# A change to a kernel

A Trainium2 kernel in raw Bass. Each change is traced through the code before it is run; then its result is given, and at the end why.

## The inputs

The reference program's inputs, by name, type and shape:

~~~text
L0_attn_x: float32 [16, 1024, 256]
L0_attn_q_w: float32 [256, 256]
L0_attn_q_b: float32 [256]
L0_attn_k_w: float32 [256, 256]
L0_attn_k_b: float32 [256]
L0_attn_v_w: float32 [256, 256]
L0_attn_v_b: float32 [256]
L0_attn_o_w: float32 [256, 256]
L0_attn_o_b: float32 [256]
L0_ffn_w_gate: float32 [704, 256]
L0_ffn_w_up: float32 [704, 256]
L0_ffn_w_down: float32 [256, 704]
L0_c: float32 [16, 256]
L0_wmod: float32 [256, 1536]
~~~

## The kernel

This version passes the check below. Parts that the changes do not touch are left out, as marked.

~~~python
import itertools
import math
from contextlib import ExitStack
import concourse.bass as bass
from concourse import mybir
ALU = mybir.AluOpType
ACT = mybir.ActivationFunctionType
AX = mybir.AxisListType
F32 = mybir.dt.float32
BF16 = mybir.dt.bfloat16
I32 = mybir.dt.int32
U32 = mybir.dt.uint32
P = 128
BANK = 512
B, S, D = 16, 1024, 256
H, HD = 16, 16
G = 4
NG = H // G
T = S // P
C = D // P
FF = 704
FH = FF // 2
GU = 2 * FF // P
FC = -(-FF // P)
BLOCK = 16
EPS = 1e-5
SPLIT = 6 * HD
KS = SPLIT + 6
KT = KS + 3
Q_PARTS = (0, 0, 0, 1, 1, 2)
K_PARTS = (0, 1, 2, 0, 1, 0)
VW = HD + 1
MASKED = -3.0e38
MAGIC = 1.5 * 2.0 ** 22
BELOW = 1.0 - 2.0 ** -24
RSQRT_GUESS = float(0x5F3759DF)
UNITS = (("q", 0), ("k", 0), ("q", 1), ("k", 1))
PART_SLOT = (0, 1, 2, 0)
P_SLOTS = 3
NPAIR = T // 2
STEPS = [(kt, c) for kt in range(T) for c in range(2) if c == 1 or kt < T // 2]
NS = len(STEPS)
TILES = [(0, 0, 4), (1, 0, 4), (2, 0, 2), (2, 2, 2), (3, 0, 2), (3, 2, 2)] + [(qt, h, 1) for qt in range(4, T) for h in range(G)]
NT = len(TILES)
DIAGONAL = [s for s, (kt, c) in enumerate(STEPS) if c == kt // (T // 2)]
def together(s):
    return max(1, BANK // span(s)[1]) if span(s)[1] in (P, 2 * P) else 1
def jobs_of(s):
    return G // together(s)
def tile_pitch(heads, w):
    return BANK if heads == 2 else w
def span(s):
    kt, c = STEPS[s]
    q0 = max(kt * P, c * BANK)
    return q0, (c + 1) * BANK - q0
def cols(w):
    return max(0.42e-3 * w, 0.1)
class Plan:
    RINGS = {"A": ("PE", "ACT"), "D": ("PE", "DVE"), "Q": ("DVE", "POOL")}
    BANKS, AHEAD = 6, {"A": 4, "D": 2, "Q": 2}
    def __init__(self):
        self.jobs, self.order = {}, {e: [] for e in ("PE", "ACT", "DVE", "POOL", "SP")}
        self.bank, self.before = {}, {}
    def add(self, engine, event, cost, due, *after, lag=0.06, ring=None, takes=None, lock=None, banks=0):
        self.jobs[engine, event] = (cost, due, [a for a in after if a], lag, ring, takes, lock, banks)
    def settle(self):
        jobs, done, free = self.jobs, {}, {e: 0.0 for e in self.order}
# ... lines 68 to 80 left out
        def place(banks):
            found = None
            for n in range(0, self.BANKS, banks):
                mine = range(n, n + banks)
                if any(owner[k] and owner[k] not in done for k in mine):
                    continue
                t = max(done[owner[k]] if owner[k] else 0.0 for k in mine)
                pair = owner[n ^ 1]
                rank = (t, banks == 1 and not (pair and pair not in done), n)
                if found is None or rank < found:
                    found = rank
            return found
# ... lines 93 to 144 left out
        self.done = done
        self.rings = filled
        return self
def plan():
    p = Plan()
    L = 240.0
    def pe(event, cost, due, *after, ring, on, takes_cost, then=(), lock=None, banks=1):
        p.add("PE", event, cost, due, *after, lag=0.22, ring=ring, lock=lock, banks=banks)
        p.add(on, event, takes_cost, due, ("PE", event), *then, takes=ring)
    def projections(b, at):
# ... lines 155 to 168 left out
        for u in range(4):
            for hf in range(2):
                due = at + (0.12 + 0.12 * u) * L
                pe(("U", b, u, hf), 1.75, due, ("ACT", ("TR", b, 0, hf)), ("ACT", ("TR", b, 1, hf)), last, ring="A", on="ACT",
                   takes_cost=0.7, then=(("POOL", ("SPL", b, u - 2)),) if u >= 2 else ())
                last = ("PE", ("U", b, u, hf))
            free = [("SP", ("MOVE", b, 0, g)) for g in (0, 1)] if u == 3 else \
                [("SP", ("MOVE", b - 1, (3, 1, 2)[u], g)) for g in ((2, 3), (0, 1), (2, 3))[u]]
            p.add("POOL", ("SPL", b, u), 6.5, due, ("ACT", ("U", b, u, 0)), ("ACT", ("U", b, u, 1)),
                  ("POOL", ("SPL", b, u - 1)) if u else ("POOL", ("SPL", b - 1, 3)), *free)
        for u, g in ((0, 0), (1, 0), (0, 1), (1, 1), (2, 2), (3, 2), (2, 3), (3, 3)):
            p.add("SP", ("MOVE", b, u, g), 3.9, at + (g + 1) * L / NG, ("POOL", ("SPL", b, u)),
                  ("PE", ("T", b - 1, g, NS - 1, jobs_of(NS - 1) - 1)), ("SP", ("TOP", b - 1, g + 1)) if g + 1 < NG else None, lag=6.0)
        for v in range(2):
            pe(("V", b, v), 3.5, at + L, ("ACT", ("TR", b, 0, 1)), ("ACT", ("TR", b, 1, 1)),
               ("ACT", ("T", b - 1, NG - 1, NS - 1, jobs_of(NS - 1) - 1)), ("PE", ("V", b, 0)) if v else None, ring="D", on="DVE",
               takes_cost=1.75, banks=2, then=(("PE", ("PV", b - 1, NG - 1, NS - 1)),))
    def maxima(b, at):
        n, last = 0, ("PE", ("S", b - 1, NG - 1, NT - 1))
        for g in range(NG):
            for j, (qt, _, heads) in enumerate(TILES):
                w = (qt + 1) * P
                due = at + L * n / (NG * sum(h * (q + 1) * P for q, _, h in TILES)) - 20.0
                pe(("S", b, g, j), 0.65 if qt == 0 else heads * (cols(w) + 0.11) if w <= BANK else cols(BANK) + cols(w - BANK), due, last,
                   *((("SP", ("MOVE", b, u, g)) for u in (2 * (g // 2), 2 * (g // 2) + 1)) if j == 0 else ()),
                   ring="D", on="DVE", takes_cost=(0.2 if w <= BANK else 0.33) + 1.042e-3 * w * heads, banks=-(-heads * tile_pitch(heads, w) // BANK),
                   then=(("DVE", ("SM", b, g - 1) if g else ("SM", b - 1, NG - 1)),) if j == 0 else ())
                last = ("PE", ("S", b, g, j))
                n += heads * w
            old = ("MT", b, g - 1) if g else ("MT", b - 1, NG - 1)
            p.add("DVE", ("SM", b, g), 1.5, due, ("DVE", ("S", b, g, NT - 1)), ("DVE", old))
            older = ("TOP", b, g - 2) if g >= 2 else ("TOP", b - 1, g + 2)
            pe(("MT", b, g), 0.1, due, ("DVE", ("SM", b, g)), ring="D", on="DVE", takes_cost=0.27, then=(("SP", older),))
            p.add("SP", ("TOP", b, g), 0.8, due - 30.0, ("DVE", ("MT", b, g)), lag=4.0)
    def attention(b, at):
        n, last = 0, ("PE", ("T", b - 1, NG - 1, NS - 1, jobs_of(NS - 1) - 1))
        for g in range(NG):
            for s in range(NS):
                w = span(s)[1]
                heads = together(s)
                for i in range(jobs_of(s)):
                    due = at + L * n / (NG * NS * G)
                    old = b * NG * NS + n // G - P_SLOTS
                    pe(("T", b, g, s, i), 0.63 if heads == G else heads * (cols(w) + (0.1 if s in DIAGONAL else 0.0)) + 0.01, due, last,
                       ("SP", ("TOP", b, g)) if (s, i) == (0, 0) else None, ring="A", on="ACT",
                       takes_cost=0.17 + 0.833e-3 * w * heads,
                       then=(("PE", ("PV", old // (NG * NS), old // NS % NG, old % NS)),) if i == 0 else ())
                    last = ("PE", ("T", b, g, s, i))
                    n += heads
                p.add("PE", ("PV", b, g, s), 1.9e-3 * w + 0.03, due + 3, ("ACT", ("T", b, g, s, jobs_of(s) - 1)),
                      ("PE", ("PV", b, g, s - 1)) if s else None, ("ACT", ("CO", b, g - 1) if g else ("CO", b - 1, NG - 1)) if s == 0 else None,
                      ("DVE", ("V", b, 1)) if (g, s) == (0, 0) else None,
                      ("PE", ("ON", b, g - 1) if g else ("ON", b - 1, NG - 1)) if s == NS - 1 else None, lag=0.22)
            p.add("ACT", ("CO", b, g), 1.2, due, ("PE", ("PV", b, g, NS - 1)))
            pe(("ON", b, g), 1.2, due + 6, ("ACT", ("CO", b, g)), ("PE", ("OT", b - 1, C - 1, 1)), ring="D", on="DVE",
               takes_cost=1.15, banks=2, then=(("DVE", ("ON", b, g - 1)),) if g else ())
    def residual(b, at):
        p.add("SP", ("GROW", b), 0.7, at, ("POOL", ("WG", b - 1)), lag=3.0)
        p.add("POOL", ("OB", b), 0.75, at + 10.0, ("SP", ("GROW", b)), ("POOL", ("FOLD", b - 1, NPAIR - 1)))
        p.add("POOL", ("WG", b), 1.3, at + 12.0, ("POOL", ("OB", b)), ("PE", ("O", b - 1, NPAIR - 1)))
        p.add("SP", ("FROW", b), 0.7, at + L, ("POOL", ("RES", b - 1, T - 1)), lag=3.0)
        for r in range(NPAIR):
            p.add("SP", ("XIN", b, r), 0.7, at + L * (r + 2) / NPAIR, ("SP", ("OUT", b - 1, r)), lag=3.0)
            p.add("POOL", ("FOLD", b, r), 1.3, at + L * (r + 2) / NPAIR, ("SP", ("XIN", b, r)), ("POOL", ("OB", b)),
                  ("POOL", ("FOLD", b, r - 1)) if r else None)
    def feed_forward(b, at):
        for c in range(C):
            for hf in range(2):
                pe(("OT", b, c, hf), 0.55, at + 1.0, ("DVE", ("ON", b, NG - 1)), ("PE", ("V", b + 1, 1)), ring="A", on="ACT",
                   takes_cost=0.59)
        for r in range(NPAIR):
            pe(("O", b, r), 1.75, at + 2.0 + r, ("ACT", ("OT", b, 0, r // 2)), ("ACT", ("OT", b, 1, r // 2)), ("POOL", ("WG", b)),
               ring="D", on="DVE", takes_cost=2.0, then=(("POOL", ("FOLD", b, r)), ("DVE", ("LN", b - 1, NPAIR - 1))))
        p.add("DVE", ("LR", b), 2.4, at + 6.0, *(("DVE", ("O", b, r)) for r in range(NPAIR)))
        first, every = at + 0.06 * L, 0.235 * L
        for r in range(NPAIR):
            due = first + r * every
            pair = lambda n: (b, r + n) if r + n >= 0 else (b - 1, r + n + NPAIR)
            tile = lambda t: (b, t) if t >= 0 else (b - 1, t + T)
            p.add("DVE", ("LN", b, r), 2.6, due, ("DVE", ("LR", b)), ("SP", ("FROW", b)), ("PE", ("XT", *pair(-2))),
                  ("DVE", ("HQ", *tile(2 * r - 3))))
            p.add("DVE", ("XR", b, r), 1.35, due + 2, ("DVE", ("LN", b, r)), ("DVE", ("XQ", *pair(-1))))
            p.add("DVE", ("XQ", b, r), 2.75, due + 4, ("DVE", ("XR", b, r)), ring="Q")
            p.add("POOL", ("XQ", b, r), 2.6, due + 6, ("DVE", ("XQ", b, r)), takes="Q")
            pe(("XT", b, r), 0.55, due + 8, ("POOL", ("XQ", b, r)), ("PE", ("UP", *tile(2 * r - 3))),
               ring="A", on="ACT", takes_cost=0.59)
            for t in (2 * r, 2 * r + 1):
                late = due + 10 + 0.5 * every * (t % 2)
                for k in range(2):
                    pe(("GA", b, t, k), 1.2, due + 10 + k, ("ACT", ("XT", b, r)), ("PE", ("HT", *tile(2 * r - 1), 1)),
                       ("PE", ("GA", b, t, 0)) if k else (("PE", ("GA", b, t - 1, 1)) if t % 2 else None),
                       ring="A", on="ACT", takes_cost=1.8 if 2 * (t % 2) + k in (0, 3) else 0.5,
                       lock=((b, r), t % 2 == 1 and k == 1))
                pe(("UP", b, t), 2.4, late + 2, ("PE", ("GA", b, t, 1)), ("PE", ("UP", *tile(t - 1))), ring="D", on="DVE",
                   takes_cost=0.95, banks=2, then=(("ACT", ("GA", b, t, 1)),))
                p.add("DVE", ("HR", b, t), 1.75, late + 4, ("DVE", ("UP", b, t)), ("DVE", ("HQ", *tile(t - 1))))
                p.add("DVE", ("HQ", b, t), 3.15, late + 6, ("DVE", ("HR", b, t)), ring="Q")
                p.add("POOL", ("HQ", b, t), 3.4, late + 8, ("DVE", ("HQ", b, t)), takes="Q")
                for k in range(2):
                    pe(("HT", b, t, k), 0.55 if k == 0 else 0.3, late + 12, ("POOL", ("HQ", b, t)),
                       ("PE", ("HT", b, t, 0)) if k else None, ("PE", ("DN", *tile(t - 2))), ring="A", on="ACT",
                       takes_cost=0.59 if k == 0 else 0.38)
                pe(("DN", b, t), 2.75, late + 14, ("ACT", ("HT", b, t, 1)), ("PE", ("DN", *tile(t - 1))), ring="D", on="DVE",
                   takes_cost=0.47, then=(("POOL", ("RES", *tile(t - 2))),))
                p.add("POOL", ("RES", b, t), 0.8, late + 16, ("DVE", ("DN", b, t)), ("POOL", ("RES", *tile(t - 1))))
            p.add("SP", ("OUT", b, r), 0.7, due + every, ("POOL", ("RES", b, 2 * r + 1)), lag=3.5)
    for b in range(B):
        projections(b, (b - 1) * L)
        maxima(b, b * L - L / NG)
        attention(b, b * L)
        residual(b, b * L)
        feed_forward(b, (b + 1) * L)
    return p.settle()
SETUP = ([("CT",)] + [("MM", n) for n in range(3)] + [("MC",)]
         + [("WT", n) for n in range(-(-GU // 2))] + [("WD", m, k) for m in range(C) for k in range(2)])
SETUP_A = [e for e in SETUP if e[0] in ("CT", "MC", "WT", "WD")]
SETUP_D = [e for e in SETUP if e[0] == "MM"]
PLAN = plan()
NUMBER = {r: {e: n for n, e in enumerate(setup + PLAN.rings[r], 1)} for r, setup in (("A", SETUP_A), ("D", SETUP_D), ("Q", []))}
def adaln_block(nc, x, wq, bq, wk, bk, wv, bv, wo, bo, w_gu, w_down, cond, w_mod, out):
    start_slope = 2.0 ** (-8.0 / H)
    slopes = [start_slope * start_slope ** i for i in range(H)]
    rows_dram = nc.dram_tensor("rows_dram", (B, 4 * D), F32).ap()
    with ExitStack() as ctx:
        def sb(name, shape, dt=F32):
            return ctx.enter_context(nc.sbuf_tensor(name, shape, dt))
        def sem(name):
            return ctx.enter_context(nc.semaphore(name))
        banks = ctx.enter_context(nc.psum_tensor("banks", [P, Plan.BANKS * BANK], F32))
        o_acc = ctx.enter_context(nc.psum_tensor("o_acc", [P, 2 * BANK], F32))
# ... lines 299 to 319 left out
        hqT = [sb(f"hqT{n}", [P, FC, P]) for n in range(2)]
        delta = [sb(f"delta{n}", [P, D]) for n in range(2)]
        wqT, wkT, wvT, woT, wog = (sb(n, [P, C, D]) for n in ("wqT", "wkT", "wvT", "woT", "wog"))
        wguT = sb("wguT", [P, C, 2 * FF])
        wdT = sb("wdT", [P, FC, D])
        bqc, bkc = sb("bqc", [P, C]), sb("bkc", [P, C])
        bv_row, bo_row = sb("bv_row", [P, D]), sb("bo_row", [P, D])
        modc = sb("modc", [P, 2 * C, B])
        mask = sb("mask", [P, S], BF16)
        maskT = sb("maskT", [P, P], BF16)
        ident, identb = sb("ident", [P, P]), sb("identb", [P, P], BF16)
        stats = sb("stats", [P, T, 6])
        mv, rs = ([sb(f"{n}{k}", shape) for k in range(2)] for n, shape in (("mv", [P, T, 2]), ("rs", [P, T])))
        ve, tn = sb("ve", [P, T]), sb("tn", [P, T])
        top = sb("top", [P, G * T])
        top_rest = sb("top_rest", [P, G * T])
        top_parts = sb("top_parts", [P, 3, G * T], BF16)
        topT = [sb(f"topT{n}", [3 * G * T, P], BF16) for n in range(2)]
        rden = [sb(f"rden{n}", [P, T, G]) for n in range(2)]
        amax, inv = ({k: sb(n + k, [P, w // BLOCK]) for k, w in (("X", 2 * D), ("H", FF))} for n in ("amax", "inv"))
        scales = {k: [sb(f"scale{k}{n}", [P, w // BLOCK]) for n in range(2)] for k, w in (("X", 2 * D), ("H", FF))}
        tiniest = sb("tiniest", [P, FF // BLOCK])
        w_mod_sb = qa[0][:, 0:3, :].rearrange("p a n -> p (a n)").bitcast(F32)
        w_mod_sb2 = qa[1][:, 0:3, :].rearrange("p a n -> p (a n)").bitcast(F32)
        wraw = xr[:, :, :].rearrange("p t f -> p (t f)")
        wraw2 = otok[:, :, :].rearrange("p t f -> p (t f)")
        c_sb = arena[0:B, 0:D]
        csT = arena[:, D:D + C * B].rearrange("p (c n) -> p c n", c=C)
        mod = arena[0:B, 2 * D:8 * D].rearrange("p (a f) -> p a f", a=6)
        gate_abs = arena[0:B, 8 * D:9 * D]
        slope_row = sb("slope_row", [1, 8, H])
# ... lines 351 to 366 left out
        part_in = {(u, g): sem(f"part_in_{u}_{g}") for u in range(4) for g in (2 * (u // 2), 2 * (u // 2) + 1)}
        top_ready = sem("top_ready")
        top_in = [sem(f"top_in{g}") for g in range(NG)]
        rounded, gridded, quant_done = (sem(n) for n in ("rounded", "gridded", "quant_done"))
        x2_done = sem("x2_done")
        vector_step = sem("vector_step")
# ... lines 373 to 378 left out
        def setup_bank(event):
            n = SETUP_A.index(event) % 2 if event in SETUP_A else 2 + SETUP_D.index(event) % 2
            return banks[:, n * BANK:(n + 1) * BANK]
        def bank(event):
            first, number = PLAN.bank[event]
            return banks[:, first * BANK:(first + number) * BANK]
# ... lines 385 to 387 left out
        def _(sp):
# ... lines 389 to 416 left out
            def batch_tiles(a, b, r):
                return a[b].rearrange("(t p) f -> p t f", p=P)[:, 2 * r:2 * r + 2, :]
            for e in PLAN.order["SP"]:
# ... lines 420 to 442 left out
                elif kind == "MOVE":
# ... lines 444 to 451 left out
                    for r, part in enumerate(order):
                        sp.dma_start(dst[r * HD:(r + 1) * HD, :, :], src[half:half + 64, part, :]).then_inc(part_in[u, g], 16)
                elif kind == "TOP":
                    g = e[2]
# ... lines 456 to 461 left out
        def _(pe):
            def open_setup(e):
                if e in SETUP_A and SETUP_A.index(e) >= 2:
                    pe.wait_ge(a_free, SETUP_A.index(e) - 1)
                if e in SETUP_D and SETUP_D.index(e) >= 2:
                    pe.wait_ge(d_free, SETUP_D.index(e) - 1)
                return setup_bank(e)
            def open_banks(e, a=(), d=()):
                for sem, number, setup, read in ((a_free, in_a, SETUP_A, a), (d_free, in_d, SETUP_D, d)):
                    before = [number.get(o, 0) if o else len(setup) for o in PLAN.before[e]]
                    done = max(before + [number[r] for r in read])
                    if done:
                        pe.wait_ge(sem, done)
                return bank(e)
            def setup():
# ... lines 477 to 520 left out
            def run():
                for e in PLAN.order["PE"]:
# ... lines 523 to 579 left out
                    elif kind == "MT":
                        ps = open_banks(e)
                        pe.wait_ge(top_ready, b * NG + e[2] + 1)
                        pe.transpose(ps[0:3 * G * T, 0:P // 2].bitcast(BF16),
                                     top_parts[:, :, :].rearrange("p a n -> p (a n)"), identb[:, :]).then_inc(d_full, 1)
                    elif kind == "ON":
                        ps = open_banks(e)
# ... lines 587 to 631 left out
                    elif kind == "XT":
                        r = e[2]
                        ps = open_banks(e)
                        pe.wait_ge(quant_done, in_q["XQ", b, r])
                        for c in range(C):
                            for j in range(2):
# ... lines 638 to 658 left out
                    elif kind == "HT":
                        _, _, t, k = e
                        ps = open_banks(e)
                        pe.wait_ge(quant_done, in_q["HQ", b, t])
                        for j in range(4 if k == 0 else FC - 4):
                            mm = pe.transpose(ps[:, j * P:(j + 1) * P], hid[t % 2][:, (4 * k + j) * P:(4 * k + j + 1) * P],
# ... lines 665 to 709 left out
            def run():
                for e in PLAN.order["ACT"]:
                    kind, b = e[0], e[1]
                    if kind == "CO":
                        act.wait_ge(pv_done, (b * NG + e[2] + 1) * NS)
                        for c in range(2):
                            nc.scalar.copy(oT[:, c * BANK:(c + 1) * BANK], o_acc[:, c * BANK:(c + 1) * BANK]).then_inc(o_free, 1)
                        continue
                    ps = bank(e)
                    full = in_a[e]
                    if kind == "T":
                        _, _, g, s, j = e
                        _, w = span(s)
                        heads = together(s)
                        if (b, g, s, j) == (0, 0, 0, 0):
                            act.wait_ge(rows_out, 64)
                        if j == 0 and (b * NG + g) * NS + s >= P_SLOTS:
                            act.wait_ge(pv_done, (b * NG + g) * NS + (s - P_SLOTS + 1))
                        act.wait_ge(a_full, full)
                        nc.scalar.activation(probs[:, s % P_SLOTS, j * heads:(j + 1) * heads, 0:w],
                                             ps[:, 0:heads * w].rearrange("p (h q) -> p h q", h=heads), ACT.Exp).then_inc(a_free, 1)
                    elif kind == "TR":
                        _, _, c, hf = e
                        act.wait_ge(a_full, full)
                        nc.scalar.activation(featT[:, c, hf * BANK:(hf + 1) * BANK], ps[:, :], ACT.Identity,
                                             bias=modc[:, C + c, b:b + 1], scale=modc[:, c, b:b + 1]).then_inc(a_free, 1)
                    elif kind == "U":
                        _, _, u, hf = e
                        name, m = UNITS[u]
                        if u >= 2 and hf == 0:
                            act.wait_ge(split_done, b * 4 + (u - 1))
                        act.wait_ge(a_full, full)
                        bias, factor = (bqc, 1.0 / math.sqrt(HD)) if name == "q" else (bkc, 1.0)
                        nc.scalar.activation(qk[u % 2][:, hf * BANK:(hf + 1) * BANK], ps[:, :], ACT.Identity,
                                             bias=bias[:, m:m + 1], scale=factor).then_inc(a_free, 1)
                    elif kind == "OT":
                        _, _, c, hf = e
                        act.wait_ge(a_full, full)
                        nc.scalar.copy(featT[:, c, hf * BANK:(hf + 1) * BANK], ps[:, :]).then_inc(a_free, 1)
                    elif kind == "XT":
                        act.wait_ge(a_full, full)
                        nc.scalar.copy(xqT[e[2] % 2][:, :, :], ps[:, :].rearrange("p (c n) -> p c n", c=C)).then_inc(a_free, 1)
                    elif kind == "GA":
                        _, _, t, k = e
                        act.wait_ge(a_full, full)
                        nc.scalar.activation(hid[t % 2][:, k * FH:(k + 1) * FH], ps[:, 0:FH], ACT.Silu).then_inc(a_free, 1)
                    elif kind == "HT":
                        _, _, t, k = e
                        nch = 4 if k == 0 else FC - 4
                        act.wait_ge(a_full, full)
                        nc.scalar.copy(hqT[t % 2][:, 4 * k:4 * k + nch, :],
                                       ps[:, 0:nch * P].rearrange("p (c n) -> p c n", n=P)).then_inc(a_free, 1)
# ... lines 762 to 771 left out
        def _(pool):
            nc.gpsimd.memset(ident[:, :], 0.0).then_inc(mask_set, 1)
            nc.gpsimd.memset(identb[:, :], 0.0).then_inc(mask_set, 1)
            nc.gpsimd.memset(mask[:, :], 0.0).then_inc(mask_set, 1)
            nc.gpsimd.memset(maskT[:, :], 0.0).then_inc(mask_set, 1)
            pool.wait_ge(mask_set, 4)
            for m in (ident, identb):
                nc.gpsimd.affine_select(out=m[:, :], in_=m[:, :], compare_op=ALU.not_equal, fill=1.0, base=0,
# ... lines 780 to 782 left out
            nc.gpsimd.affine_select(out=maskT[:, :], in_=maskT[:, :], compare_op=ALU.is_ge, fill=MASKED, base=0,
                                    pattern=[[1, P]], channel_multiplier=-1).then_inc(ident_set, 1)
            nc.gpsimd.memset(wdT[:, FC - 1, :], 0.0).then_inc(pool_set, 1)
            for n, (dst, base, pattern) in enumerate(((pos_a, -S // 2, [[P, T], [0, P]]), (pos_b, 0, [[0, T], [1, P]]))):
                pool.wait_ge(pool_set, n + 1)
                nc.gpsimd.iota(dst[SPLIT:KS, :].rearrange("p (t n) -> p t n", t=T), pattern=pattern, base=base,
                               channel_multiplier=0, allow_small_or_imprecise_dtypes=True).then_inc(pool_set, 1)
            pool.wait_ge(pool_set, 3)
            nc.gpsimd.memset(ones[SPLIT:KS, :], 1.0).then_inc(pool_set, 1)
            pool.wait_ge(pool_set, 4)
            for g in range(NG):
                nc.gpsimd.memset(ka[g][SPLIT:KT, :, :], 1.0).then_inc(ones_set, 1)
                pool.wait_ge(ones_set, g + 1)
            for m in range(2):
                nc.gpsimd.memset(hid[m][:, FF:FC * P], 0.0).then_inc(pad_clear, 1)
            def split(b, u):
                dst = parts[PART_SLOT[u]]
                if u == 3:
                    for g in (0, 1):
                        pool.wait_ge(part_in[0, g], b * 96 + 96)
                elif b:
                    old = (3, 1, 2)[u]
                    for g in (2 * (old // 2), 2 * (old // 2) + 1):
                        pool.wait_ge(part_in[old, g], b * 96)
                pool.wait_ge(a_free, max(in_a["U", b, u, hf] for hf in range(2)))
                done = b * 4 + u + 1
                nc.gpsimd.tensor_scalar(dst[:, 0, :], qk[u % 2], 1.0, 1.0, ALU.mult, ALU.mult).then_inc(high_done, 1)
                pool.wait_ge(high_done, done)
                nc.gpsimd.tensor_tensor(qk[u % 2], qk[u % 2], dst[:, 0, :], ALU.subtract).then_inc(rest_done, 1)
                pool.wait_ge(rest_done, done)
                nc.gpsimd.tensor_scalar(dst[:, 1, :], qk[u % 2], 1.0, 1.0, ALU.mult, ALU.mult).then_inc(mid_done, 1)
                pool.wait_ge(mid_done, done)
                nc.gpsimd.tensor_tensor(dst[:, 2, :], qk[u % 2], dst[:, 1, :], ALU.subtract).then_inc(split_done, 1)
            def run():
                for e in PLAN.order["POOL"]:
                    kind, b = e[0], e[1]
                    if kind == "SPL":
                        split(b, e[2])
                    elif kind == "OB":
                        pool.wait_ge(ga_in, b * 16 + 16)
                        if b:
                            pool.wait_ge(folded, b * NPAIR)
                        nc.gpsimd.tensor_tensor(obg[:, :], bo_row[:, :], ga_row[:, :], ALU.mult).then_inc(obg_ready, 1)
                    elif kind == "WG":
                        if b:
                            pool.wait_ge(d_full, in_d["O", b - 1, NPAIR - 1])
                        nc.gpsimd.tensor_tensor(wog[:, :, :], woT[:, :, :],
                                                ga_row[:, :].unsqueeze(1).broadcast_to((P, C, D)), ALU.mult).then_inc(wog_ready, 1)
                    elif kind == "FOLD":
                        t = 2 * e[2]
                        pool.wait_ge(obg_ready, b + 1)
                        pool.wait_ge(xr_in[e[2]], b * 16 + 16)
                        nc.gpsimd.tensor_tensor(xr[:, t:t + 2, :], xr[:, t:t + 2, :],
                                                obg[:, :].unsqueeze(1).broadcast_to((P, 2, D)), ALU.add).then_inc(folded, 1)
                    elif kind in ("XQ", "HQ"):
                        done = in_q[e]
                        turn = done % 2
                        w = 2 * D if kind == "XQ" else FF
                        u = (xb if kind == "XQ" else hid)[e[2] % 2][:, 0:w]
                        m, sc = tm[turn][:, 0:w], scales[kind[0]][e[2] % 2][:, :]
                        pool.wait_ge(rounded, done)
                        nc.gpsimd.tensor_tensor(u, u, m, ALU.subtract).then_inc(gridded, 1)
                        pool.wait_ge(gridded, done)
                        blocks = u.rearrange("p (n k) -> p n k", k=BLOCK)
                        nc.gpsimd.tensor_tensor(blocks, blocks, sc.unsqueeze(2).broadcast_to((P, w // BLOCK, BLOCK)),
                                                ALU.mult).then_inc(quant_done, 1)
                    elif kind == "RES":
                        t = e[2]
                        pool.wait_ge(d_free, in_d["DN", b, t])
                        nc.gpsimd.tensor_tensor(xr[:, t, :], xr[:, t, :], delta[t % 2][:, :], ALU.add).then_inc(x2_done, 1)
            run()
        @block.vector
        def _(dve):
            steps = itertools.count(1)
            def step(ins):
                ins.then_inc(vector_step, 1)
                dve.wait_ge(vector_step, next(steps))
            def rsqrt(k):
                var, y = mv[k][:, :, 1], rs[k][:, :]
                v, a = ve[:, :], tn[:, :]
                step(nc.vector.tensor_scalar(v, var, EPS, None, ALU.add))
                step(nc.vector.tensor_scalar(y.bitcast(I32), v.bitcast(I32), -0.5, RSQRT_GUESS, ALU.mult, ALU.add))
                for _ in range(3):
                    step(nc.vector.tensor_tensor(a, y, y, ALU.mult))
                    step(nc.vector.scalar_tensor_tensor(out=a, in0=a, scalar=-0.5, in1=v, op0=ALU.mult, op1=ALU.mult))
                    step(nc.vector.scalar_tensor_tensor(out=y, in0=a, scalar=1.5, in1=y, op0=ALU.add, op1=ALU.mult))
            def moments(k, src, t0, n):
                for t in range(t0, t0 + n):
                    ins = nc.vector.bn_stats(stats[:, t, :], src[:, t, :])
                step(ins)
                for t in range(t0, t0 + n):
                    ins = nc.vector.bn_aggr(mv[k][:, t, :], stats[:, t, :])
                step(ins)
            blocks = lambda ap: ap.rearrange("p (n k) -> p n k", k=BLOCK)
            spread = lambda ap: ap.unsqueeze(2).broadcast_to((P, ap.shape[-1], BLOCK))
            def block_scales(src, am, sc, iv):
                step(nc.vector.tensor_reduce(am, blocks(src), AX.X, ALU.max, apply_absolute_value=True))
                step(nc.vector.scalar_tensor_tensor(out=sc, in0=am, scalar=1.0 / 6.0, in1=tiniest[:, 0:am.shape[-1]],
                                                    op0=ALU.mult, op1=ALU.max))
                step(nc.vector.reciprocal(iv, sc))
            def round_to_grid(u, iv, m):
                step(nc.vector.scalar_tensor_tensor(out=blocks(u), in0=blocks(u), scalar=BELOW, in1=spread(iv),
                                                    op0=ALU.mult, op1=ALU.mult))
                step(nc.vector.tensor_scalar(m.bitcast(U32), u.bitcast(U32), 0x7F800000, None, ALU.bitwise_and))
                step(nc.vector.tensor_scalar(m, m, 1.0, MAGIC, ALU.max, ALU.mult))
                return nc.vector.tensor_tensor(u, u, m, ALU.add)
            def quantise(tile, n):
                nb = n // BLOCK
                m, am, sc, iv = tm[0][:, 0:n], amax["H"][:, 0:nb], scales["H"][0][:, 0:nb], inv["H"][:, 0:nb]
                block_scales(tile, am, sc, iv)
                step(round_to_grid(tile, iv, m))
                step(nc.vector.tensor_tensor(tile, tile, m, ALU.subtract))
                return nc.vector.tensor_tensor(blocks(tile), blocks(tile), spread(sc), ALU.mult)
            def run():
                for e in PLAN.order["DVE"]:
                    kind, b = e[0], e[1]
                    if kind == "S":
                        _, _, g, j = e
                        qt, h0, heads = TILES[j]
                        w = (qt + 1) * P
                        ps = bank(e)[:, 0:w]
                        if heads > 1:
                            pitch = tile_pitch(heads, w)
                            ps = bank(e)[:, 0:heads * pitch].rearrange("p (h k) -> p h k", h=heads)[:, :, 0:w]
                        dve.wait_ge(d_full, in_d[e])
                        tops = top[:, :].rearrange("p (h t) -> p h t", h=G)[:, h0:h0 + heads, qt]
                        if heads > 1:
                            nc.vector.tensor_reduce(tops, ps, AX.X, ALU.max).then_inc(d_free, 1)
                        else:
                            nc.vector.tensor_tensor_reduce(out=ps, in0=ps, in1=mask[:, S - w:S], scale=1.0, scalar=MASKED,
                                                           op0=ALU.add, op1=ALU.max, accum_out=tops).then_inc(d_free, 1)
                    elif kind == "SM":
                        dve.wait_ge(d_free, in_d["S", b, e[2], NT - 1])
                        step(nc.vector.tensor_scalar(top_parts[:, 0, :], top[:, :], -1.0, None, ALU.mult))
                        step(nc.vector.scalar_tensor_tensor(out=top_rest[:, :], in0=top[:, :], scalar=-1.0, in1=top_parts[:, 0, :],
                                                            op0=ALU.mult, op1=ALU.subtract))
                        step(nc.vector.tensor_copy(top_parts[:, 1, :], top_rest[:, :]))
                        nc.vector.tensor_tensor(top_parts[:, 2, :], top_rest[:, :], top_parts[:, 1, :],
                                                ALU.subtract).then_inc(top_ready, 1)
                    elif kind == "MT":
                        g = e[2]
                        if g >= 2:
                            dve.wait_ge(top_in[g - 2], b * 16 + 16)
                        elif b:
                            dve.wait_ge(top_in[g + 2], b * 16)
                        dve.wait_ge(d_full, in_d[e])
                        nc.vector.tensor_copy(topT[g % 2][:, :],
                                              bank(e)[0:3 * G * T, 0:P // 2].bitcast(BF16)).then_inc(d_free, 1)
                    elif kind == "ON":
                        g = e[2]
                        o = bank(e).rearrange("p (t h w) -> p t h w", t=T, h=G)
                        dve.wait_ge(d_full, in_d[e])
                        rd = rden[g % 2][:, :, :]
                        step(nc.vector.reciprocal(rd, o[:, :, :, HD]))
                        dst = otok[:, :, g * G * HD:(g + 1) * G * HD].rearrange("p t (h w) -> p t h w", h=G)
                        nc.vector.tensor_tensor(dst, o[:, :, :, 0:HD], rd.unsqueeze(3).broadcast_to((P, T, G, HD)),
                                                ALU.mult).then_inc(d_free, 1)
                    elif kind == "N1":
                        dve.wait_ge(x_in, b * 16 + 16)
# ... lines 942 to 944 left out
                    elif kind == "N3":
                        for t in range(4 * e[2], 4 * e[2] + 4):
                            ins = nc.vector.tensor_scalar(xa[:, t, :], xa[:, t, :], mv[0][:, t, 0:1], rs[0][:, t:t + 1],
                                                          ALU.subtract, ALU.mult)
                        ins.then_inc(xn_ready, 1)
                    elif kind == "V":
# ... lines 951 to 973 left out
                    elif kind == "LN":
# ... lines 975 to 985 left out
                        for j in range(2):
                            ins = nc.vector.scalar_tensor_tensor(out=h2[:, j, :], in0=h2[:, j, :],
                                                                 scalar=rs[1][:, 2 * r + j:2 * r + j + 1],
                                                                 in1=sb_row, op0=ALU.mult, op1=ALU.add)
                        step(ins)
                    elif kind in ("XR", "HR"):
                        k = kind[0]
                        if kind == "HR":
                            dve.wait_ge(d_free, in_d["UP", b, e[2]])
                        block_scales(xb[e[2] % 2][:, :] if k == "X" else hid[e[2] % 2][:, 0:FF],
                                     amax[k][:, :], scales[k][e[2] % 2][:, :], inv[k][:, :])
                    elif kind in ("XQ", "HQ"):
                        done = in_q[e]
                        u, w = (xb[e[2] % 2][:, :], 2 * D) if kind == "XQ" else (hid[e[2] % 2][:, 0:FF], FF)
                        if done > 2:
                            dve.wait_ge(quant_done, done - 2)
                        round_to_grid(u, inv[kind[0]][:, :], tm[done % 2][:, 0:w]).then_inc(rounded, 1)
                    elif kind == "UP":
                        t = e[2]
# ... lines 1005 to 1007 left out
                        h1 = halves(hid[t % 2][:, 0:FF], FH)
                        nc.vector.tensor_tensor(h1, h1, halves(bank(e), BANK), ALU.mult).then_inc(d_free, 1)
                    elif kind == "DN":
                        t = e[2]
                        if b * T + t >= 2:
                            dve.wait_ge(x2_done, b * T + t - 1)
                        dve.wait_ge(d_full, in_d[e])
                        nc.vector.tensor_tensor(delta[t % 2][:, :], bank(e)[:, 0:D], gb_row, ALU.mult).then_inc(d_free, 1)
            for k in range(3):
                for i, s in enumerate(slopes):
                    rest_of = f32(s)
                    for _ in range(k):
                        rest_of = rest_of - bf16(rest_of)
                    part = bf16(rest_of)
                    nc.vector.memset(slope_row[:, 2 * k, i:i + 1], part)
                    nc.vector.memset(slope_row[:, 2 * k + 1, i:i + 1], part)
            step(nc.vector.memset(slope_row[:, 6:8, :], 0.0))
            nc.vector.memset(slope_row[:, 6, 0:6:2], 1.0)
            step(nc.vector.memset(slope_row[:, 7, 1:6:2], 1.0))
            dve.sem_inc(tiny_set, 1)
            nc.vector.memset(va[:, :, :, HD:VW], 1.0)
            nc.vector.memset(tiniest[:, :], 1e-12)
            step(nc.vector.memset(o_acc[:, :], 0.0))
            dve.wait_ge(pool_set, 4)
            dve.wait_ge(slope_in, 48)
            step(nc.vector.tensor_scalar(pos_b[SPLIT:KS, :], pos_b[SPLIT:KS, :], is_b[SPLIT:KS, :], None, ALU.mult))
            nc.vector.scalar_tensor_tensor(out=pos_a[SPLIT:KS, :], in0=pos_a[SPLIT:KS, :], scalar=is_a[SPLIT:KS, :],
                                           in1=pos_b[SPLIT:KS, :], op0=ALU.mult, op1=ALU.add).then_inc(pos_ready, 1)
            for n in range(3):
                e = ("MM", n)
                dve.wait_ge(d_full, in_d[e])
                nc.vector.tensor_copy(mod[:, 2 * n:2 * n + 2, :],
                                      setup_bank(e)[0:B, :].rearrange("p (a f) -> p a f", a=2)).then_inc(d_free, 1)
            dve.wait_ge(d_free, in_d["MM", 2])
            for k in (1, 4):
                step(nc.vector.tensor_scalar(mod[:, k, :], mod[:, k, :], 1.0, None, ALU.add))
            for k in (2, 5):
                step(nc.vector.scalar_tensor_tensor(out=gate_abs, in0=mod[:, k, :], scalar=-1.0, in1=mod[:, k, :],
                                                    op0=ALU.mult, op1=ALU.max))
                step(nc.vector.tensor_scalar(gate_abs, gate_abs, 0.25, None, ALU.max))
                step(nc.vector.tensor_scalar(mod[:, k, :], mod[:, k, :], 0.0, 2.0, ALU.is_ge, ALU.mult))
                step(nc.vector.scalar_tensor_tensor(out=mod[:, k, :], in0=mod[:, k, :], scalar=-1.0, in1=gate_abs,
                                                    op0=ALU.add, op1=ALU.mult))
            dve.sem_inc(mod_ready, 1)
            for g in range(NG):
                for i in range(G):
                    nc.vector.tensor_scalar(qa[g][SPLIT:KS, i, :], ones[SPLIT:KS, :],
                                            slope_col[SPLIT:KS, g * G + i:g * G + i + 1], None, ALU.mult).then_inc(static_rows, 1)
            dve.wait_ge(static_rows, H)
            dve.wait_ge(key_rows, NG)
            dve.wait_ge(w_in[1], 32)
            for n in range(-(-GU // 2)):
                w = 2 * D if 2 * n + 1 < GU else D
                tile = wraw[:, 2 * n * D:2 * n * D + w] if n < 4 else wraw2[:, (2 * n - 8) * D:(2 * n - 8) * D + w]
                quantise(tile, w).then_inc(wq_ready, 1)
                dve.wait_ge(wq_ready, n + 1)
            dve.wait_ge(w_in[3], 16)
            for m in range(C):
                tile = wraw[:, m * FF:(m + 1) * FF]
                quantise(tile, FF).then_inc(wq_ready, 1)
                dve.wait_ge(wq_ready, 7 + m)
            dve.wait_ge(w_in[2], 16 * 8)
            dve.sem_inc(o_clear, 1)
            run()
def f32(v):
    import numpy as np
    return float(np.float32(v))
def bf16(v):
    if v == 0:
        return 0.0
    m, e = math.frexp(v)
    return math.ldexp(round(m * 256), e - 8)
def kernel(**inputs):
# ... lines 1081 to 1083 left out
    def turned(w):
        return np.ascontiguousarray(w.T)
    def by_dim(a):
        return np.ascontiguousarray(a.reshape(a.shape[:-1] + (NG, G, HD)).swapaxes(-1, -2).reshape(a.shape))
    def column(v):
        return np.ascontiguousarray(v.reshape(C, P).T)
# ... lines 1090 to 1101 left out
    args = [nc.dram_tensor(k, v.shape, mybir.dt.from_np(v.dtype), kind="ExternalInput").ap() for k, v in arrays.items()]
    args.append(nc.dram_tensor("out_x", (B, S, D), F32, kind="ExternalOutput").ap())
# ... lines 1104 to 1107 left out
~~~

## The check

Each version is built for the chip and then run in the instruction-level simulator with its race detector on. The run must end, and the outputs must be finite and agree with the reference within bounds. A version can fail by a data race, a semaphore race, a deadlock, NaN or inf, wrong values, a read of memory that it has not written, or a refusal by the build. The simulator fills memory that was never written with NaN and refuses most reads of bytes that still belong to an earlier tile.

## Change 1, to the kernel above

~~~diff
--- before.py
+++ after.py
@@ -196,7 +196,7 @@
                 last = ("PE", ("S", b, g, j))
                 n += heads * w
             old = ("MT", b, g - 1) if g else ("MT", b - 1, NG - 1)
-            p.add("DVE", ("SM", b, g), 1.5, due, ("DVE", ("S", b, g, NT - 1)), ("DVE", old))
+            p.add("DVE", ("SM", b, g), 0.85, due, ("DVE", ("S", b, g, NT - 1)), ("DVE", old))
             older = ("TOP", b, g - 2) if g >= 2 else ("TOP", b - 1, g + 2)
             pe(("MT", b, g), 0.1, due, ("DVE", ("SM", b, g)), ring="D", on="DVE", takes_cost=0.27, then=(("SP", older),))
             p.add("SP", ("TOP", b, g), 0.8, due - 30.0, ("DVE", ("MT", b, g)), lag=4.0)
@@ -248,8 +248,8 @@
             p.add("DVE", ("LN", b, r), 2.6, due, ("DVE", ("LR", b)), ("SP", ("FROW", b)), ("PE", ("XT", *pair(-2))),
                   ("DVE", ("HQ", *tile(2 * r - 3))))
             p.add("DVE", ("XR", b, r), 1.35, due + 2, ("DVE", ("LN", b, r)), ("DVE", ("XQ", *pair(-1))))
-            p.add("DVE", ("XQ", b, r), 2.75, due + 4, ("DVE", ("XR", b, r)), ring="Q")
-            p.add("POOL", ("XQ", b, r), 2.6, due + 6, ("DVE", ("XQ", b, r)), takes="Q")
+            p.add("DVE", ("XQ", b, r), 2.1, due + 4, ("DVE", ("XR", b, r)), ring="Q")
+            p.add("POOL", ("XQ", b, r), 3.15, due + 6, ("DVE", ("XQ", b, r)), takes="Q")
             pe(("XT", b, r), 0.55, due + 8, ("POOL", ("XQ", b, r)), ("PE", ("UP", *tile(2 * r - 3))),
                ring="A", on="ACT", takes_cost=0.59)
             for t in (2 * r, 2 * r + 1):
@@ -262,8 +262,8 @@
                 pe(("UP", b, t), 2.4, late + 2, ("PE", ("GA", b, t, 1)), ("PE", ("UP", *tile(t - 1))), ring="D", on="DVE",
                    takes_cost=0.95, banks=2, then=(("ACT", ("GA", b, t, 1)),))
                 p.add("DVE", ("HR", b, t), 1.75, late + 4, ("DVE", ("UP", b, t)), ("DVE", ("HQ", *tile(t - 1))))
-                p.add("DVE", ("HQ", b, t), 3.15, late + 6, ("DVE", ("HR", b, t)), ring="Q")
-                p.add("POOL", ("HQ", b, t), 3.4, late + 8, ("DVE", ("HQ", b, t)), takes="Q")
+                p.add("DVE", ("HQ", b, t), 2.6, late + 6, ("DVE", ("HR", b, t)), ring="Q")
+                p.add("POOL", ("HQ", b, t), 4.15, late + 8, ("DVE", ("HQ", b, t)), takes="Q")
                 for k in range(2):
                     pe(("HT", b, t, k), 0.55 if k == 0 else 0.3, late + 12, ("POOL", ("HQ", b, t)),
                        ("PE", ("HT", b, t, 0)) if k else None, ("PE", ("DN", *tile(t - 2))), ring="A", on="ACT",
@@ -332,7 +332,7 @@
         mv, rs = ([sb(f"{n}{k}", shape) for k in range(2)] for n, shape in (("mv", [P, T, 2]), ("rs", [P, T])))
         ve, tn = sb("ve", [P, T]), sb("tn", [P, T])
         top = sb("top", [P, G * T])
-        top_rest = sb("top_rest", [P, G * T])
+        top_rest, zeros = sb("top_rest", [P, G * T]), sb("zeros", [P, G * T])
         top_parts = sb("top_parts", [P, 3, G * T], BF16)
         topT = [sb(f"topT{n}", [3 * G * T, P], BF16) for n in range(2)]
         rden = [sb(f"rden{n}", [P, T, G]) for n in range(2)]
@@ -841,8 +841,10 @@
                         u = (xb if kind == "XQ" else hid)[e[2] % 2][:, 0:w]
                         m, sc = tm[turn][:, 0:w], scales[kind[0]][e[2] % 2][:, :]
                         pool.wait_ge(rounded, done)
-                        nc.gpsimd.tensor_tensor(u, u, m, ALU.subtract).then_inc(gridded, 1)
-                        pool.wait_ge(gridded, done)
+                        nc.gpsimd.tensor_scalar(m, m, MAGIC, 1.0, ALU.max, ALU.mult).then_inc(gridded, 1)
+                        pool.wait_ge(gridded, 2 * done - 1)
+                        nc.gpsimd.tensor_tensor(u, m, u, ALU.subtract).then_inc(gridded, 1)
+                        pool.wait_ge(gridded, 2 * done)
                         blocks = u.rearrange("p (n k) -> p n k", k=BLOCK)
                         nc.gpsimd.tensor_tensor(blocks, blocks, sc.unsqueeze(2).broadcast_to((P, w // BLOCK, BLOCK)),
                                                 ALU.mult).then_inc(quant_done, 1)
@@ -877,21 +879,20 @@
             spread = lambda ap: ap.unsqueeze(2).broadcast_to((P, ap.shape[-1], BLOCK))
             def block_scales(src, am, sc, iv):
                 step(nc.vector.tensor_reduce(am, blocks(src), AX.X, ALU.max, apply_absolute_value=True))
-                step(nc.vector.scalar_tensor_tensor(out=sc, in0=am, scalar=1.0 / 6.0, in1=tiniest[:, 0:am.shape[-1]],
-                                                    op0=ALU.mult, op1=ALU.max))
+                step(nc.vector.scalar_tensor_tensor(out=sc, in0=am, scalar=-1.0 / 6.0, in1=tiniest[:, 0:am.shape[-1]],
+                                                    op0=ALU.mult, op1=ALU.min))
                 step(nc.vector.reciprocal(iv, sc))
             def round_to_grid(u, iv, m):
-                step(nc.vector.scalar_tensor_tensor(out=blocks(u), in0=blocks(u), scalar=BELOW, in1=spread(iv),
+                step(nc.vector.scalar_tensor_tensor(out=blocks(u), in0=blocks(u), scalar=-BELOW, in1=spread(iv),
                                                     op0=ALU.mult, op1=ALU.mult))
-                step(nc.vector.tensor_scalar(m.bitcast(U32), u.bitcast(U32), 0x7F800000, None, ALU.bitwise_and))
-                step(nc.vector.tensor_scalar(m, m, 1.0, MAGIC, ALU.max, ALU.mult))
-                return nc.vector.tensor_tensor(u, u, m, ALU.add)
+                step(nc.vector.tensor_scalar(m.bitcast(U32), u.bitcast(U32), 0x40800000, 0x0B400000, ALU.bitwise_and, ALU.bitwise_or))
+                return nc.vector.scalar_tensor_tensor(out=u, in0=m, scalar=MAGIC, in1=u, op0=ALU.max, op1=ALU.add)
             def quantise(tile, n):
                 nb = n // BLOCK
                 m, am, sc, iv = tm[0][:, 0:n], amax["H"][:, 0:nb], scales["H"][0][:, 0:nb], inv["H"][:, 0:nb]
                 block_scales(tile, am, sc, iv)
                 step(round_to_grid(tile, iv, m))
-                step(nc.vector.tensor_tensor(tile, tile, m, ALU.subtract))
+                step(nc.vector.scalar_tensor_tensor(out=tile, in0=m, scalar=MAGIC, in1=tile, op0=ALU.max, op1=ALU.subtract))
                 return nc.vector.tensor_tensor(blocks(tile), blocks(tile), spread(sc), ALU.mult)
             def run():
                 for e in PLAN.order["DVE"]:
@@ -913,12 +914,15 @@
                                                            op0=ALU.add, op1=ALU.max, accum_out=tops).then_inc(d_free, 1)
                     elif kind == "SM":
                         dve.wait_ge(d_free, in_d["S", b, e[2], NT - 1])
-                        step(nc.vector.tensor_scalar(top_parts[:, 0, :], top[:, :], -1.0, None, ALU.mult))
-                        step(nc.vector.scalar_tensor_tensor(out=top_rest[:, :], in0=top[:, :], scalar=-1.0, in1=top_parts[:, 0, :],
+                        part = [top_parts[:, n, :] for n in range(3)]
+                        step(nc.vector.scalar_tensor_tensor(out=part[0], in0=top[:, :], scalar=-1.0, in1=zeros[:, :],
+                                                            op0=ALU.mult, op1=ALU.add))
+                        step(nc.vector.scalar_tensor_tensor(out=top_rest[:, :], in0=top[:, :], scalar=-1.0, in1=part[0],
                                                             op0=ALU.mult, op1=ALU.subtract))
-                        step(nc.vector.tensor_copy(top_parts[:, 1, :], top_rest[:, :]))
-                        nc.vector.tensor_tensor(top_parts[:, 2, :], top_rest[:, :], top_parts[:, 1, :],
-                                                ALU.subtract).then_inc(top_ready, 1)
+                        step(nc.vector.scalar_tensor_tensor(out=part[1], in0=top_rest[:, :], scalar=1.0, in1=zeros[:, :],
+                                                            op0=ALU.mult, op1=ALU.add))
+                        nc.vector.scalar_tensor_tensor(out=part[2], in0=top_rest[:, :], scalar=1.0, in1=part[1],
+                                                       op0=ALU.mult, op1=ALU.subtract).then_inc(top_ready, 1)
                     elif kind == "MT":
                         g = e[2]
                         if g >= 2:
@@ -1026,7 +1030,8 @@
             step(nc.vector.memset(slope_row[:, 7, 1:6:2], 1.0))
             dve.sem_inc(tiny_set, 1)
             nc.vector.memset(va[:, :, :, HD:VW], 1.0)
-            nc.vector.memset(tiniest[:, :], 1e-12)
+            nc.vector.memset(tiniest[:, :], -1e-12)
+            nc.vector.memset(zeros[:, :], 0.0)
             step(nc.vector.memset(o_acc[:, :], 0.0))
             dve.wait_ge(pool_set, 4)
             dve.wait_ge(slope_in, 48)
~~~

### Trace

1. The diff, hunk by hunk.
 - Plan: `SM` cost 1.5 to 0.85; DVE `XQ`/`HQ` costs lowered; POOL `XQ`/`HQ` costs raised. No dependency, ring or lock is edited.
 - New SBUF tensor `zeros`, [P, 32] F32.
 - POOL `XQ`/`HQ`: a new `tensor_scalar` rewrites `m` (`tm[turn]`), `gridded` goes up twice per event, and the subtraction becomes `m - u`.
 - `block_scales`: factor -1/6 and `min`. `round_to_grid`: factor `-BELOW`, a two-op bit operation on `m`, then a fused max and add.
 - `quantise`: fused max and subtract.
 - `SM`: four `scalar_tensor_tensor` instructions over `top`, `top_rest`, `top_parts` and `zeros`.
 - Setup: `tiniest` becomes -1e-12, and `zeros` is set to 0.0.

2. Does the new bit pattern give the old magic constant? The old code took `m = max(2^floor(log2|u|), 1) * MAGIC`, with MAGIC = 1.5·2^22 = 0x4AC00000.
 The new code takes `(bits & 0x40800000) | 0x0B400000`.
 - |u| in [4, 8): exponent field 129, so the AND gives 0x40800000 and the OR gives 0x4BC00000 = 1.5·2^24 = 4·MAGIC.
 - |u| in [2, 4): field 128, so 0x40000000, then 0x4B400000 = 1.5·2^23 = 2·MAGIC.
 - |u| in [1, 2): field 127, so 0x00800000, then 0x0BC00000, a tiny positive normal number; max with MAGIC gives MAGIC.
 - |u| below 1, or zero: bit 30 is clear, so the result is 0x0B400000 or 0x0BC00000; max gives MAGIC.
 The sign bit is masked out. |u| cannot reach 8, because a block's maximum scales to about 6. All four ranges agree with the old values.

3. Is the two-op bitwise `tensor_scalar` legal with these immediates? Input and output are both viewed as U32 and both ops are bitwise. The Trainium skill (scalar operands and raw-bit mode) says AND and OR are exact on the 32-bit lane and an immediate there is a raw 32-bit pattern. Both constants also have few significant bits, so passing through an fp32 number would not lose any. The old instruction already handed an integer mask to the same call.

4. Do the signs cancel? `sc = min(am * (-1/6), -1e-12)` is the negative of the old scale. For am = 12, sc = -2 and iv = -0.5. Then u = x·(-BELOW)·(-0.5), positive for positive x, as before. Adding `max(m, MAGIC)` rounds as before.
 POOL then forms `m - u` = -q, and `-q * sc` = q·|sc|. For x = 12: u is just below 6, m = 4·MAGIC has spacing 2, so q = 6, -q = -6, and -6·-2 = 12.
 An all-zero block gives sc = -1e-12, a finite iv of -1e12, q = 0 and a product of zero, possibly -0. The setup path, `max(m, MAGIC) - tile`, also gives -q and multiplies by the same negative `sc`. Every printed use of `tiniest` sits in `block_scales`, whose `min` matches the new sign. The values are unchanged.

5. Does POOL see the clamped `m`? DVE's fused instruction uses max internally and leaves the raw bits in `tm`. POOL's added `tensor_scalar(m, m, MAGIC, 1.0, ALU.max, ALU.mult)` stores the clamped value before the subtraction, so for u in [0, 2) it subtracts from MAGIC and not from the tiny number. Its operands are F32 in SBUF with immediates; the engine already runs two-op `tensor_scalar`.

6. Counts on `gridded`. Event done = 1: the clamp raises it to 1, `wait_ge(gridded, 1)`; the subtraction raises it to 2, `wait_ge(gridded, 2)`. A middle event, 96: waits 191 and 192. The last: B·(NPAIR + T) = 16·12 = 192, waits 383 and 384. The passing code waited for `done` with one increment per event, which already needed POOL's order to be the Q numbering. No other printed line uses `gridded`. Each increment is waited for before the next one is issued, so one wait cannot be met by different increments.

7. Is POOL's write to `tm` a race? DVE's final instruction of `round_to_grid` reads `m` and increments `rounded`; POOL waits `rounded >= done` before writing. In the other direction DVE rewrites `tm[done % 2]` after `wait_ge(quant_done, done - 2)`, and POOL's `quant_done` follows its wait on `gridded` 2·done. For done = 3, DVE waits for quant_done 1, after which event 1's clamp and subtraction on `tm[1]` have completed. For done = 1 and 2 the two buffers are fresh on POOL. Setup uses `tm[0]` on DVE with every stage stepped or waited through `wq_ready`. Both directions are fenced.

8. Neighbours on DVE. The bit operation is stepped before the fused max-add, which reads `m` and `u`; `u` was stepped one instruction earlier. In `quantise`, `step(round_to_grid(...))` precedes the fused subtraction, which is stepped before the multiply. No intermediate is read before its wait.

9. `SM`. `part[0]` = -top + 0 in bf16; `top_rest` = -top - part[0]; `part[1]` = rest + 0 in bf16; `part[2]` = rest - part[1]. These are the old numbers. The first three are stepped and the fourth raises `top_ready` once. All shapes are [P, 32], all inputs start at partition 0, so the mixed-quadrant VectorE hang cannot apply. None of these outputs is an accumulator or a reduction, and bf16 outputs were already written by a subtraction.

10. Who writes `zeros` before `SM`? `nc.vector.memset(zeros[:, :], 0.0)` stands before the stepped `memset(o_acc)` on the same queue, with many stepped instructions before `run()`. The Trainium skill describes the VectorE queue as strict FIFO; `tiniest` sits in the same place. Growth is 128 bytes per partition; part of the allocations is left out, so no total is formed.

11. Could the new costs reorder the engines into a fault? `settle` is partly left out. The printed dependencies are intact. A sample: `HR(t)` rewrites `scales["H"][t % 2]`, last read by POOL's `HQ(t-2)`. PE `HT(t-2)` waits `quant_done` for that event; `GA(t)` comes after it on PE by a declared dependency, `UP(t)` after `GA`, and `HR` after `UP` through `d_free`. For t = 2r+1, `GA` follows `GA(2r)`, which follows `HT(2r-1)`, that is t-2. That chain does not depend on costs. `hid` is protected by the same chain. `inv` is guarded because `XR` follows the previous `XQ`, and `HR` the previous `HQ`, on DVE.

12. Weighing. Arithmetic, signs, counts and buffer reuse all close. The riskiest new access is POOL's write to `tm[turn]`, closed by `pool.wait_ge(rounded, done)` on one side and `dve.wait_ge(quant_done, done - 2)` on the other. What remains is an order produced by the new costs that exposes a dependency in unseen lines, and SBUF space that cannot be totalled. The forecast is a pass.

Verdict before the run: it passes the check (chance of passing: 86 in 100).

### Result

The version passed the check. It also gave the right result on a Trainium2 chip.

## Why change 1 passed

A near version was refused by the build:

~~~text
ValueError: I-32905: Engine Pool is invalid for TensorScalarPtr instruction. Must be DVE. A scalar_tensor_tensor runs only on the Vector engine (DVE), and the compiler refuses the program. Use nc.vector.scalar_tensor_tensor
  line 1107, in kernel: adaln_block(nc, *args)
  line 771, in adaln_block: @block.gpsimd
  line 853, in _: run()
  line 844, in run: nc.gpsimd.scalar_tensor_tensor(out=u, in0=m, scalar=-MAGIC, in1=u, op0=ALU.mult, op1=ALU.add).then_inc(gridded, 1)
~~~

From that version to this one (the hunks that bear on the fault; 5 others are left out):

~~~diff
--- before.py
+++ after.py
@@ -842,6 +842,8 @@
                         m, sc = tm[turn][:, 0:w], scales[kind[0]][e[2] % 2][:, :]
                         pool.wait_ge(rounded, done)
-                        nc.gpsimd.scalar_tensor_tensor(out=u, in0=m, scalar=-MAGIC, in1=u, op0=ALU.mult, op1=ALU.add).then_inc(gridded, 1)
-                        pool.wait_ge(gridded, done)
+                        nc.gpsimd.tensor_scalar(m, m, MAGIC, 1.0, ALU.max, ALU.mult).then_inc(gridded, 1)
+                        pool.wait_ge(gridded, 2 * done - 1)
+                        nc.gpsimd.tensor_tensor(u, m, u, ALU.subtract).then_inc(gridded, 1)
+                        pool.wait_ge(gridded, 2 * done)
                         blocks = u.rearrange("p (n k) -> p n k", k=BLOCK)
                         nc.gpsimd.tensor_tensor(blocks, blocks, sc.unsqueeze(2).broadcast_to((P, w // BLOCK, BLOCK)),
~~~

The place most easily broken was the POOL half of `XQ`/`HQ`, which must subtract `u` from `max(m, MAGIC)` and not from the raw bits DVE leaves in `tm`. A fused max and subtract would be one `scalar_tensor_tensor`.

The near version put a fusion of that instruction kind on POOL, there a multiply and an add: `nc.gpsimd.scalar_tensor_tensor(out=u, in0=m, scalar=-MAGIC, in1=u, op0=ALU.mult, op1=ALU.add)`. The message names exactly that line: "A scalar_tensor_tensor runs only on the Vector engine (DVE)". That rule comes from the message.

The passing version does it in two instructions that POOL accepts, `tensor_scalar(m, m, MAGIC, 1.0, ALU.max, ALU.mult)` and `tensor_tensor(u, m, u, ALU.subtract)`. POOL already ran both kinds in `split`, and `tensor_tensor` in this branch. Every `scalar_tensor_tensor` printed from the passing version is on `nc.vector`.

The split adds a write to `tm[turn]` and a second `gridded` increment. `pool.wait_ge(rounded, done)` and DVE's `wait_ge(quant_done, done - 2)` fence the buffer. The waits `2 * done - 1` and `2 * done` separate the POOL steps. The subtraction gives the negative grid value, and the negative `sc` restores the sign.

The trace in hindsight. Step 5 decided it: it asked whether POOL's own clamp is legal and stores the value the subtraction needs, and cited an existing two-op `tensor_scalar`. It did not name the bar on `scalar_tensor_tensor` for POOL, but this version does not meet it. Steps 6 and 7 closed the new count and write: 16·12 = 192 events, last waits 383 and 384; done = 3 uses `tm[1]`, as done = 1 did.

Step 11 claims too much for t = 2, 4 and 6: `GA(2r)` is declared after `HT(2r-1)`, which is t-1, and no printed dependency puts `HT(t-2)` before it on PE. The wait of `HT(t-1)` on `quant_done` still covers POOL's `HQ(t-2)`, so `scales` is safe whatever the costs, but for `hid` at these t the order of `HT(t-2)` before `GA(t)` rests on the schedule.

Steps 10 and 11 left the space total and `settle` open, as lines are left out; the pass settles both for the checker. The chip's right result shows that run was correct.

To carry over. When a fused two-tensor operation has a twin on POOL, check the instruction kind against the engine: `scalar_tensor_tensor` is refused there. If it is split in two, recount the semaphore and fence the scratch buffer that POOL now writes.
